# A change to a kernel

A Trainium2 kernel in Tile. Each change is traced through the code before it is run; then its result is given, and at the end why.

## The inputs

From the reference program:

~~~python
kernel_name = 'mk_macaron_d1_jaxref_r4_9d5a06'
~~~

The reference program's inputs, by name, type and shape:

~~~text
L0_attn_x: float32 [4, 1024, 256]
L0_attn_lnq_s: float32 [256]
L0_attn_lnq_b: float32 [256]
L0_attn_Wq: float32 [256, 1024]
L0_attn_bq: float32 [1024]
L0_attn_lnk_s: float32 [256]
L0_attn_lnk_b: float32 [256]
L0_attn_Wk: float32 [256, 1024]
L0_attn_bk: float32 [1024]
L0_attn_lnv_s: float32 [256]
L0_attn_lnv_b: float32 [256]
L0_attn_Wv: float32 [256, 1024]
L0_attn_bv: float32 [1024]
L0_attn_Wo: float32 [1024, 256]
L0_attn_bo: float32 [256]
L0_attn_lnm_s: float32 [256]
L0_attn_lnm_b: float32 [256]
L0_attn_W1: float32 [256, 512]
L0_attn_b1: float32 [512]
L0_attn_W2: float32 [512, 256]
L0_attn_b2: float32 [256]
L0_ffn_gate_W: float32 [256, 8]
L0_ffn_W1: float32 [8, 256, 128]
L0_ffn_b1: float32 [8, 128]
L0_ffn_W2: float32 [8, 128, 256]
L0_ffn_b2: float32 [8, 256]
L0_ffn_Ws1: float32 [256, 128]
L0_ffn_bs1: float32 [128]
L0_ffn_Ws2: float32 [128, 256]
L0_ffn_bs2: float32 [256]
L0_ffn_route_scale: float32 []
~~~

## The kernel

This version passes the check below.

~~~python
import math
from itertools import chain
import concourse.bass as bass
import concourse.tile as tile
from concourse import mybir, bass_isa
from concourse.masks import make_identity
F32 = mybir.dt.float32
F16 = mybir.dt.float16
BF16 = mybir.dt.bfloat16
I32 = mybir.dt.int32
AF = mybir.ActivationFunctionType
ALU = mybir.AluOpType
AX = mybir.AxisListType
PSUM = bass.MemoryType.PSUM
P = 128
D = 256
S = 1024
NT = S // P
H = 16
HD = 64
NPAIR = H // 2
E = 8
HID = 128
MH = 512
EPS = 1e-5
CX = 4.0
CQK = 8.0
AQK = CX * CQK
CV = 8.0
AV = CX * CV
CWO = 32.0
CW1 = 32.0
CG = 16.0
CW2 = 32.0
SEXP = 1.0 / (16.0 * AQK * AQK)
CM = 1024.0
LOGP = math.log(1024.0)
FILL = 0.85
JOBS = (0.75,)
GP = 4
BLD = 2
BU = 2
BH = 1
BAT = 3
PR = (0, 0, 0)
XP = 1
AP_ = 1
BWO = 1
PLO = 8
HACT = (0, 0, 1)
NPT = 3
BPT = 2
BPK = 4
LT = 1
LV = 5
class Job:
    def __init__(self, prep, comp):
        self.prep, self.comp, self.done = prep, comp, False
class Kernel:
    def __init__(self, tc, a, nb):
        self.tc, self.nc, self.a, self.nb = tc, tc.nc, a, nb
        self.n = 0
        self.fill, self.owed = [], 0.0
        self.jobs, self.job, self.job_owed = [], None, 0.0
    def tile(self, pool, shape, dt, tag, **kw):
        self.n += 1
        return pool.tile(shape, dt, tag=tag, name=f"{tag}_{self.n}", **kw)
    def S_(self):
        return self.tile(self.psS, [P, 1024], F32, "S")
    def C_(self):
        return self.tile(self.psC, [P, 512], F32, "C")
    def F_(self):
        return self.tile(self.psF, [P, 512], F32, "F")
    def run(self):
        tc = self.tc
        with tc.tile_pool(name="const", bufs=1) as self.cp, \
             tc.tile_pool(name="main", bufs=1) as self.mp, \
             tc.tile_pool(name="dram", bufs=1, space=bass.MemoryType.DRAM) as self.dp, \
             tc.tile_pool(name="psS", bufs=2, space=PSUM) as self.psS, \
             tc.tile_pool(name="psA", bufs=1, space=PSUM) as self.psA, \
             tc.tile_pool(name="psF", bufs=2, space=PSUM) as self.psF, \
             tc.tile_pool(name="psC", bufs=1, space=PSUM) as self.psC:
            self.x1d = [self.tile(self.dp, [S, D], F32, f"x1d{b}") for b in range(self.nb)]
            self.gd = self.tile(self.dp, [2 * self.nb, E, S], F32, "gd")
            self.av = self.psA.tile([P, 4, P], F32, tag="av", name="av")
            self.xa, self.h, self.ln1, self.late = {}, {}, {}, []
            with tc.tile_pool(name="setup", bufs=3) as self.sp:
                x0 = {i: self.load_x(0, i) for i in range(2)}
                self.setup_ffn()
                first, rest = self.front(0, x0), self.setup_attention()
                self.jobs += first
                while not first[-1].done:
                    self.job_step()
                self.finish(rest)
                self.add_bo()
            with tc.tile_pool(name="att", bufs=1) as self.ap:
                self.attention()
                self.drain()
                self.finish_jobs(self.jobs[:])
    def push(self, rank, g):
        at = len(self.fill)
        while at and self.fill[at - 1][0] > rank:
            at -= 1
        self.fill.insert(at, (rank, g))
        return g
    def pump(self, budget, job_budget):
        self.owed += budget
        while self.owed > 0 and self.fill:
            self.step()
        self.owed = min(self.owed, 1.0)
        self.job_owed += job_budget
        while self.job_owed > 0 and (self.job or self.jobs):
            self.job_step()
        self.job_owed = min(self.job_owed, 1.0)
    def step(self):
        item = self.fill[0]
        c = next(item[1], None)
        if c is None:
            self.fill.remove(item)
        else:
            self.owed -= c
    def job_step(self):
        if self.job is None:
            self.job = self.jobs.pop(0)
            for _ in self.job.prep:
                pass
        c = next(self.job.comp, None)
        if c is None:
            self.job.done, self.job = True, None
        else:
            self.job_owed -= c
            if self.jobs:
                next(self.jobs[0].prep, None)
    def drain(self, g=None):
        while self.fill and (g is None or any(x[1] is g for x in self.fill)):
            self.step()
    def finish_jobs(self, jobs):
        while not all(j.done for j in jobs):
            self.job_step()
    def finish(self, g):
        for _ in g:
            pass
    def split_w(self, src, scale, col, name, width):
        nc = self.nc
        C = src.shape[1]
        if name is None:
            hi = self.tile(self.sp, [P, C, width], F16, "sph", bufs=2)
            lo = self.tile(self.sp, [P, C, width], F16, "spl", bufs=2)
        else:
            hi = self.cp.tile([P, C, width], F16, tag=name + "h", name=name + "h")
            lo = self.cp.tile([P, C, width], F16, tag=name + "l", name=name + "l")
        def go():
            for c in range(C):
                if col is not None:
                    nc.vector.tensor_scalar(src[:, c, :], src[:, c, :], col[:, c:c + 1], scale, ALU.mult, ALU.mult)
                    nc.scalar.copy(hi[:, c, :], src[:, c, :])
                    nc.vector.tensor_tensor(lo[:, c, :], src[:, c, :], hi[:, c, :], ALU.subtract)
                else:
                    nc.scalar.mul(hi[:, c, :], src[:, c, :], scale)
                    nc.vector.scalar_tensor_tensor(lo[:, c, :], src[:, c, :], scale, hi[:, c, :],
                                                   ALU.mult, ALU.subtract)
                yield 0
        return hi, lo, go()
    def split_to(self, src, scale, col, dram, at):
        C, width = src.shape[1:]
        hi, lo, g = self.split_w(src, scale, col, None, width)
        yield from g
        for i, t in enumerate((hi, lo)):
            self.nc.sync.dma_start(dram[i, :, at:at + C * width].rearrange("p (c n) -> p c n", c=C), t[:])
    def split_now(self, *args):
        hi, lo, g = self.split_w(*args)
        for _ in g:
            pass
        return hi, lo
    def cols(self, ap, n, name):
        t = self.cp.tile([P, n], F32, tag=name, name=name)
        self.nc.sync.dma_start(t[:], ap.rearrange("(c p) -> p c", p=P), allow_slow_non_contiguous=True)
        return t
    def load_w(self, ap, c, width):
        t = self.tile(self.sp, [P, c, width], F32, "wload")
        self.nc.sync.dma_start(t[:], ap.rearrange("(c p) n -> p c n", p=P))
        return t
    def bias_cols(self, w, bcol, scale, base, name):
        nc = self.nc
        n = base.shape[1]
        out = self.cp.tile([P, n], F32, tag=name, name=name)
        ps = self.av[:, 0, :]
        for i in range(n):
            for kc in range(2):
                nc.tensor.matmul(ps[:, i:i + 1], w[:, kc, i * P:(i + 1) * P], bcol[:, kc:kc + 1],
                                 start=(kc == 0), stop=(kc == 1))
        nc.vector.tensor_tensor(out[:], ps[:, :n], base[:], ALU.add)
        nc.vector.tensor_scalar(out[:], out[:], scale, None, ALU.mult)
        return out
    def row_bcast(self, ap, n, name):
        t = self.cp.tile([P, n], F32, tag=name, name=name)
        self.nc.sync.dma_start(t[:], ap.rearrange("(o n) -> o n", o=1).broadcast_to([P, n]))
        return t
    def setup_ffn(self):
        nc, a, cp = self.nc, self.a, self.cp
        self.ident = cp.tile([P, P], F32, tag="ident", name="ident")
        make_identity(nc, self.ident[:])
        gw = self.tile(self.sp, [P, 2, E], F32, "gwl", bufs=1)
        nc.sync.dma_start(gw[:], a["gW"].rearrange("(c p) n -> p c n", p=P))
        self.rs = self.row_bcast(a["rs"], 1, "rs")
        wf = self.tile(self.sp, [P, E + 1, 512], F32, "wf", bufs=1)
        for kc in range(2):
            nc.sync.dma_start(wf[:, :E, kc * HID:(kc + 1) * HID],
                              a["W1f"][:, kc * P:(kc + 1) * P, :].rearrange("e p h -> p e h"))
            nc.sync.dma_start(wf[:, E, kc * HID:(kc + 1) * HID], a["Ws1"][kc * P:(kc + 1) * P, :])
        self.b1 = cp.tile([P, E + 1], F32, tag="b1f", name="b1f")
        nc.sync.dma_start(self.b1[:, :E], a["b1f"].rearrange("e p -> p e"), allow_slow_non_contiguous=True)
        nc.sync.dma_start(self.b1[:, E:], a["bs1"].rearrange("(p o) -> p o", o=1), allow_slow_non_contiguous=True)
        nc.sync.dma_start(wf[:, :E, 2 * HID:], a["W2f"].rearrange("e p n -> p e n"))
        nc.sync.dma_start(wf[:, E, 2 * HID:], a["Ws2"])
        b2 = self.tile(self.sp, [E + 1, 1, D], F32, "b2f", bufs=1)
        nc.sync.dma_start(b2[:E, 0, :], a["b2f"])
        nc.sync.dma_start(b2[E:E + 1, 0, :], a["bs2"].rearrange("(o n) -> o n", o=1))
        self.gw = self.split_now(gw, CW1, None, "gw", E)
        self.wfs = cp.tile([P, E + 1, 2, 512], F16, tag="wfs", name="wfs")
        for e in range(E + 1):
            nc.scalar.mul(self.wfs[:, e, 0, :], wf[:, e, :], CW1)
            nc.vector.scalar_tensor_tensor(self.wfs[:, e, 1, :], wf[:, e, :], CW1, self.wfs[:, e, 0, :],
                                           ALU.mult, ALU.subtract)
        self.b2h = cp.tile([E + 1, D], F16, tag="b2h", name="b2h")
        self.b2l = cp.tile([E + 1, D], F16, tag="b2l", name="b2l")
        nc.scalar.mul(self.b2h[:], b2[:, 0, :], CW2)
        nc.vector.scalar_tensor_tensor(self.b2l[:], b2[:, 0, :], CW2, self.b2h[:], ALU.mult, ALU.subtract)
        self.rank = cp.tile([P, NT, E], F32, tag="rank", name="rank")
        nc.gpsimd.iota(self.rank[:], [[0, NT], [-1, E]], base=E, channel_multiplier=0,
                       allow_small_or_imprecise_dtypes=True)
        self.gth = cp.tile([E + 1, S], F16, tag="gth", name="gth")
        self.gtl = cp.tile([E + 1, S], F16, tag="gtl", name="gtl")
        nc.gpsimd.memset(self.gth[:], CG)
        nc.gpsimd.memset(self.gtl[:], 0.0)
    def setup_attention(self):
        nc, a, cp = self.nc, self.a, self.cp
        self.mk = cp.tile([1, 2, P], F16, tag="mk", name="mk")
        nc.gpsimd.memset(self.mk[:], 0.0)
        nc.gpsimd.memset(self.mk[:, 0, P - 1:P], -999.0)
        nc.gpsimd.memset(self.mk[:, 1, 0:1], 1.0 / SEXP)
        self.V = []
        for i in range(2):
            t = cp.tile([P, NT, 2, 129], F16, tag=f"V{i}", name=f"V{i}")
            nc.gpsimd.memset(t[:, :, :, 64:65], 1.0)
            self.V.append(t)
        yield 0
        self.wqd = self.tile(self.dp, [NPAIR, P, 3, 2, 2, P], F16, "wqd")
        self.bqkv = []
        for i, n in enumerate("qkv"):
            s = self.cols(a[f"ln{n}_s"], 2, f"ln{n}s")
            bc = self.cols(a[f"ln{n}_b"], 2, f"ln{n}b")
            base = self.cols(a[f"b{n}"], NPAIR, f"b{n}base")
            w = self.load_w(a[f"W{n}"], 2, H * HD)
            bias = self.bias_cols(w, bc, AQK if i < 2 else AV, base, f"bias{n}")
            yield 0
            hi, lo, g = self.split_w(w, CQK if i < 2 else CV, s, None, H * HD)
            yield from g
            for l, t in enumerate((hi, lo)):
                for kc in range(2):
                    nc.sync.dma_start(self.wqd[:, :, i, l, kc].rearrange("c p n -> p c n"),
                                      t[:, kc].rearrange("p (c n) -> p c n", c=NPAIR))
            self.bqkv.append(bias)
        self.wod = self.tile(self.dp, [2, P, 8 * D], F16, "wod")
        w = self.load_w(a["Wo"], 8, D)
        self.bo = self.row_bcast(a["bo"], D, "bo")
        bv = self.tile(self.sp, [P, NPAIR, P], F32, "bvb", bufs=1)
        nc.vector.tensor_copy(bv[:], self.bqkv[2][:].unsqueeze(2).to_broadcast([P, NPAIR, P]))
        ps = self.av[:, 2:4, :].rearrange("p a b -> p (a b)")
        for c in range(NPAIR):
            nc.tensor.matmul(ps, bv[:, c, :], w[:, c, :], start=(c == 0), stop=(c == NPAIR - 1))
        nc.vector.scalar_tensor_tensor(self.bo[:], ps, 1.0 / AV, self.bo[:], ALU.mult, ALU.add)
        yield from self.split_to(w, CWO, None, self.wod, 0)
        s = self.cols(a["lnm_s"], 2, "lnms")
        bc = self.cols(a["lnm_b"], 2, "lnmb")
        base = self.cols(a["b1"], 4, "b1base")
        w = self.load_w(a["W1"], 2, MH)
        self.mb1 = self.bias_cols(w, bc, 1.0, base, "mb1")
        hi, lo, g = self.split_w(w, CW1, s, "mw1", MH)
        yield from g
        self.mw1 = hi, lo
        w = self.load_w(a["W2"], 4, D)
        hi, lo, g = self.split_w(w, CW2, None, "mw2", D)
        yield from g
        self.mw2 = hi, lo
        self.mb2 = self.row_bcast(a["b2"], D, "mb2")
    def stats(self, x, mv, r, twice=False):
        nc = self.nc
        for t in range(4):
            st = self.tile(self.mp, [P, 6], F32, "bst", bufs=2)
            nc.vector.bn_stats(st[:], x[:, t, :])
            nc.vector.bn_aggr(mv[:, t, :], st[:])
            if t % 2:
                yield 0
        k = 2 if twice else 1
        v = self.tile(self.mp, [P, 4, 2], F32, "var", bufs=2)[:, :, :k]
        nc.vector.tensor_scalar(v[:, :, 0], mv[:, :, 1], EPS, None, ALU.add)
        if twice:
            nc.vector.scalar_tensor_tensor(v[:, :, 1], v[:, :, 0], EPS, mv[:, :, 1], ALU.mult, ALU.add)
        o = r[:, :, :k]
        u = self.tile(self.mp, [P, 4, 2], F32, "rsq", bufs=2)[:, :, :k]
        nc.vector.tensor_scalar(o.bitcast(I32), v.bitcast(I32), 1, None, ALU.logical_shift_right)
        nc.vector.tensor_scalar(o.bitcast(I32), o.bitcast(I32), -1, 0x5f3759df, ALU.mult, ALU.add)
        for _ in range(3):
            nc.vector.tensor_tensor(u, o, o, ALU.mult)
            nc.vector.scalar_tensor_tensor(u, u, -0.5, v, ALU.mult, ALU.mult)
            nc.vector.scalar_tensor_tensor(o, u, 1.5, o, ALU.add, ALU.mult)
        nc.vector.tensor_scalar(o[:, :, k - 1], o[:, :, k - 1], CX, None, ALU.mult)
        yield 0
    def ln_tiles(self, name, bufs=2):
        return (self.tile(self.mp, [P, 4, 2], F32, name + "mv", bufs=bufs),
                self.tile(self.mp, [P, 4, 2], F32, name + "r", bufs=bufs))
    def transposed(self, x, mv, r, xt, dma):
        nc = self.nc
        for g in range(0, 4, 2):
            xn = self.tile(self.mp, [P, 2, D], F32, "ld", bufs=BLD)
            for t in range(2):
                i = g + t
                nc.vector.tensor_scalar(xn[:, t, :], x[:, i, :], mv[:, i, 0:1], r[:, i:i + 1],
                                        ALU.subtract, ALU.mult)
            if dma:
                st = self.tile(self.mp, [P, 2, 2, D], F16, "xs", bufs=2)
                nc.scalar.copy(st[:, :, 0], xn[:])
                (nc.gpsimd if XP else nc.vector).tensor_tensor(st[:, :, 1], xn[:], st[:, :, 0], ALU.subtract)
                nc.sync.dma_start_transpose(xt[:, g:g + 2].rearrange("p t i c -> p (t i) c"),
                                            st[:].rearrange("p t i c -> p (t i c)"))
            else:
                ps = self.F_()
                pv = ps[:].rearrange("p (t k c) -> p t k c", t=2, k=2)
                for t in range(2):
                    for kc in range(2):
                        nc.tensor.transpose(pv[:, t, kc, :], xn[:, t, kc * P:(kc + 1) * P], self.ident[:])
                nc.scalar.copy(xt[:, g:g + 2, 0:2, :], pv)
                nc.vector.tensor_tensor(xt[:, g:g + 2, 2:4, :], pv, xt[:, g:g + 2, 0:2, :], ALU.subtract)
            yield 0
    def half_tile(self):
        return self.tile(self.mp, [P, 4, 4, P], F16, "xF", bufs=2)
    def mm3(self, out, wh, wl, xh, xl, first=True, last=True):
        mm = self.nc.tensor.matmul
        mm(out, wh, xh, start=first, stop=False)
        mm(out, wh, xl, start=False, stop=False)
        mm(out, wl, xh, start=False, stop=last)
    def router(self, xt, slot, half):
        nc, wk = self.nc, self.mp
        gh, gl = self.gw
        n = 4
        ps = self.F_()
        for t in range(n):
            o = ps[:, t * E:(t + 1) * E]
            for kc in range(2):
                self.mm3(o, xt[:, t, kc, :], xt[:, t, 2 + kc, :], gh[:, kc, :], gl[:, kc, :],
                         first=(kc == 0), last=(kc == 1))
        def new(tag):
            return self.tile(wk, [P, n, E], F32, tag)[:]
        def new1(tag):
            return self.tile(wk, [P, n], F32, tag)[:]
        rank = self.rank[:, :n]
        sc = new("sc")
        nc.scalar.activation(sc, ps[:, :n * E].rearrange("p (t e) -> p t e", e=E), AF.Exp, scale=-1.0 / (CX * CW1))
        nc.vector.tensor_scalar(sc, sc, 1.0, None, ALU.add)
        nc.vector.reciprocal(sc, sc)
        nc.vector.tensor_scalar(sc, sc, self.rs[:], None, ALU.mult)
        yield 0
        tops, ones = [], []
        cur = sc
        for i in range(2):
            m = new1(f"top{i}")
            nc.vector.tensor_reduce(m, cur, AX.X, ALU.max)
            eq = new("eq")
            nc.vector.tensor_tensor(eq, cur, m.unsqueeze(2).to_broadcast([P, n, E]), ALU.is_equal)
            nc.vector.tensor_tensor(eq, eq, rank, ALU.mult)
            f = new1("first")
            nc.vector.tensor_reduce(f, eq, AX.X, ALU.max)
            oh = new(f"oh{i}")
            nc.vector.tensor_tensor(oh, rank, f.unsqueeze(2).to_broadcast([P, n, E]), ALU.is_equal)
            tops.append(m)
            ones.append(oh)
            if i == 0:
                nxt = new("sc2")
                nc.vector.scalar_tensor_tensor(nxt, oh, -1e30, sc, ALU.mult, ALU.add)
                cur = nxt
            yield 0
        den = new1("den")
        nc.vector.tensor_tensor(den, tops[0], tops[1], ALU.add)
        nc.vector.reciprocal(den, den)
        nc.vector.tensor_scalar(den, den, CG, None, ALU.mult)
        g = new("gates")
        for i in range(2):
            nc.vector.tensor_tensor(tops[i], tops[i], den, ALU.mult)
            nc.vector.tensor_tensor(ones[i], ones[i], tops[i].unsqueeze(2).to_broadcast([P, n, E]), ALU.mult)
        nc.vector.tensor_tensor(g, ones[0], ones[1], ALU.add)
        yield 0
        gt = self.tile(wk, [E, 512], F32, "ld", bufs=BLD)
        ps = self.F_()
        for t in range(4):
            nc.tensor.transpose(ps[:E, t * P:(t + 1) * P], g[:, t, :], self.ident[:])
        o = slice(half * 512, half * 512 + 512)
        nc.scalar.copy(gt[:], ps[:E, :])
        nc.sync.dma_start(self.gd[slot, :, o], gt[:])
        nc.scalar.copy(self.gth[:E, o], gt[:])
        nc.vector.tensor_tensor(self.gtl[:E, o], gt[:], self.gth[:E, o], ALU.subtract)
        yield 0
    def ffn(self, x, slot, half, burst, before=None, after=None):
        nc, wk = self.nc, self.mp
        mm = nc.tensor.matmul
        xt = None
        def prep():
            nonlocal xt
            mv, r = self.ln_tiles("f")
            yield from self.stats(x(), mv, r)
            xt = self.half_tile()
            yield from self.transposed(x(), mv, r[:, :, 0], xt, not burst)
            yield from self.router(xt, slot, half)
        def first(q, out):
            qs = slice(half * 512 + q * 256, half * 512 + q * 256 + 256)
            u = self.tile(wk, [P, E + 1, 256], F32, "u", bufs=BU)
            ts = slice(q * 2, q * 2 + 2)
            for es in ((0, 1, 2, 3), (4, 5, 6, 7), (8,)) if burst else ((0, 1), (2, 3), (4, 5), (6, 7), (8,)):
                ps = self.S_() if burst else self.F_()
                for i, e in enumerate(es):
                    o = ps[:, i * 256:i * 256 + 256]
                    for kc in range(2):
                        ks = slice(kc * HID, (kc + 1) * HID)
                        self.mm3(o.rearrange("p (t c) -> p t c", t=2), self.wfs[:, e, 0, ks], self.wfs[:, e, 1, ks],
                                 xt[:, ts, kc, :], xt[:, ts, 2 + kc, :], first=(kc == 0), last=(kc == 1))
                    nc.scalar.activation(u[:, e, :], o, AF.Gelu if burst else AF.Identity, bias=self.b1[:, e:e + 1],
                                         scale=1.0 / (CX * CW1))
                yield 0.65 * len(es)
            if not burst:
                nc.scalar.activation(u[:], u[:], AF.Gelu)
            hp = self.tile(wk, [P, 2, E + 1, 256], F16, "hp", bufs=BH)
            for g in range(4):
                es = slice(g * 2, g * 2 + 2)
                gb = self.tile(wk, [P, 2, 256], F32, "gb", bufs=2)
                nc.sync.dma_start(gb[:], self.gd[slot, es, qs].unsqueeze(0).broadcast_to([P, 2, 256]))
                (nc.gpsimd if g < GP else nc.vector).tensor_tensor(u[:, es], u[:, es], gb[:], ALU.mult)
                nc.scalar.copy(hp[:, 0, es], u[:, es])
                nc.vector.tensor_tensor(hp[:, 1, es], u[:, es], hp[:, 0, es], ALU.subtract)
                yield 0
            nc.scalar.mul(hp[:, 0, E], u[:, E], CG)
            nc.vector.scalar_tensor_tensor(hp[:, 1, E], u[:, E], CG, hp[:, 0, E], ALU.mult, ALU.subtract)
            out.append(hp)
            yield 0
        def second(q, hp):
            acc = self.C_()
            for e in range(E + 1):
                wh, wl = self.wfs[:, e, 0, 256:], self.wfs[:, e, 1, 256:]
                for t in range(2):
                    ts = slice(t * P, (t + 1) * P)
                    o = acc[:, t * D:(t + 1) * D]
                    mm(o, hp[:, 0, e, ts], wh, start=(e == 0 and t == 0), stop=False, skip_group_check=True)
                    mm(o, hp[:, 0, e, ts], wl, start=False, stop=False, skip_group_check=True)
                    mm(o, hp[:, 1, e, ts], wh, start=False, stop=False, skip_group_check=True)
                    if e == E:
                        tg = slice(half * 512 + q * 256 + t * P, half * 512 + q * 256 + (t + 1) * P)
                        mm(o, self.gth[:, tg], self.b2h[:], start=False, stop=False, skip_group_check=True)
                        mm(o, self.gth[:, tg], self.b2l[:], start=False, stop=False, skip_group_check=True)
                        mm(o, self.gtl[:, tg], self.b2h[:], start=False, stop=True, skip_group_check=True)
                yield 0.65
            xs = x()[:, q * 2:q * 2 + 2, :].rearrange("p t d -> p (t d)")
            nc.vector.scalar_tensor_tensor(xs, acc[:], 0.5 / (CG * CW2), xs, ALU.mult, ALU.add)
        def comp():
            hid = []
            yield from first(0, hid)
            yield from first(1, hid)
            yield from second(0, hid[0])
            yield from second(1, hid[1])
            yield from after()
        return Job(prep(), comp())
    def half_of(self, a, half):
        return a[half * 512:half * 512 + 512].rearrange("(t p) d -> p t d", p=P)
    def load_x(self, b, half):
        x = self.tile(self.mp, [P, 4, D], F32, "x", bufs=2)
        self.nc.sync.dma_start(x[:], self.half_of(self.a["x"][b], half))
        return x
    def front(self, b, xs=None):
        nc = self.nc
        self.ln1[b] = []
        xs = xs or {}
        def job(half):
            def x():
                if half not in xs:
                    xs[half] = self.load_x(b, half)
                return xs[half]
            def after():
                nc.sync.dma_start(self.half_of(self.x1d[b], half), x()[:])
                ln = self.ln_tiles("a", 6)
                self.ln1[b].append(ln)
                yield from self.stats(x(), *ln, True)
                if b == 0:
                    yield from self.front_ln(b, half, x())
            return self.ffn(x, 2 * b, half, b == 0, after=after)
        return [job(0), job(1)]
    def front_ln(self, b, half, x=None):
        nc, mp = self.nc, self.mp
        if half == 0:
            self.h[b] = self.tile(mp, [P, NT, D], F32, "h", bufs=2)
            self.xa[b] = self.tile(mp, [P, NT, 4, P], F16, "xA")
        hs = slice(half * 4, half * 4 + 4)
        h, xa = self.h[b][:, hs], self.xa[b][:, hs]
        if x is None:
            x = h
            nc.sync.dma_start(h, self.half_of(self.x1d[b], half))
        mv, r = self.ln1[b][half]
        yield from self.transposed(x, mv, r[:, :, 1], xa, b > 0)
        for t in range(4):
            nc.vector.tensor_scalar(h[:, t, :], x[:, t, :], mv[:, t, 0:1], r[:, t, 0:1], ALU.subtract, ALU.mult)
        self.late.append(h)
        if b:
            self.add_bo()
        yield 0
    def add_bo(self):
        for h in self.late:
            self.nc.gpsimd.tensor_tensor(h, h, self.bo[:].unsqueeze(1).to_broadcast([P, 4, D]), ALU.add)
        self.late = []
    def project_qk(self, b, p):
        nc = self.nc
        xa = self.xa[b]
        w = self.tile(self.mp, [P, 3, 2, 2, P], F16, "wq", bufs=2)
        nc.sync.dma_start(w[:], self.wqd[p])
        self.wq[b, p] = w
        st = self.staged[b, p] = []
        for i in range(2):
            wh, wl, bias = w[:, i, 0], w[:, i, 1], self.bqkv[i]
            hi = self.tile(self.ap, [P, S], F16, "qk"[i] + "hi", bufs=2 - i)
            lo = self.tile(self.ap, [P, S], F16, "qk"[i] + "lo", bufs=1 + i)
            for g in range(2):
                o = slice(g * 512, g * 512 + 512)
                ps = self.F_()
                for kc in range(2):
                    self.mm3(ps[:].rearrange("p (t c) -> p t c", t=4), wh[:, kc], wl[:, kc],
                             xa[:, g * 4:g * 4 + 4, kc, :], xa[:, g * 4:g * 4 + 4, 2 + kc, :],
                             first=(kc == 0), last=(kc == 1))
                nc.scalar.activation(hi[:, o], ps[:], AF.Identity, bias=bias[:, p:p + 1], scale=1.0)
                nc.vector.scalar_tensor_tensor(lo[:, o], ps[:], bias[:, p:p + 1], hi[:, o], ALU.add, ALU.subtract)
                yield 1.3
            st += [hi, lo]
    def stack(self, b, p, j):
        dma = self.nc.sync.dma_start
        qh, ql, kh, kl = self.staged[b, p]
        r = slice(j * 64, j * 64 + 64)
        A = self.tile(self.ap, [P, S], F16, "A", bufs=2)
        C = self.tile(self.ap, [P, S], F16, "C", bufs=2)
        dma(A[0:64, :], qh[r, :])
        dma(A[64:128, :], ql[r, :])
        dma(C[0:64, :], kh[r, :])
        dma(C[64:128, :], kh[r, :])
        self.stacks[b, p, j] = A, C, qh[r, :], kl[r, :]
    def project_v(self, b, p):
        nc = self.nc
        xa = self.xa[b]
        V = self.V[(b * NPAIR + p) % 2]
        w = self.wq.pop((b, p))
        wh, wl = w[:, 2, 0], w[:, 2, 1]
        for g in range(2):
            ps = self.F_()
            for t in range(4):
                for kc in range(2):
                    self.mm3(ps[:, t * P:(t + 1) * P], xa[:, g * 4 + t, kc, :], xa[:, g * 4 + t, 2 + kc, :], wh[:, kc], wl[:, kc],
                             first=(kc == 0), last=(kc == 1))
            src = ps[:].rearrange("p (t j d) -> p t j d", t=4, j=2)
            vs = V[:, g * 4:g * 4 + 4]
            nc.scalar.copy(vs[:, :, :, 0:64], src)
            nc.vector.tensor_tensor(vs[:, :, :, 65:129], src, vs[:, :, :, 0:64], ALU.subtract)
            yield 1.4
    def att_transposed(self, b, p, att):
        nc = self.nc
        st = self.tile(self.ap, [P, 2, S], F16, "pk", bufs=BPK)
        av = att[:].rearrange("p t d -> p (t d)")
        nc.scalar.copy(st[:, 0], av)
        (nc.gpsimd if AP_ else nc.vector).tensor_tensor(st[:, 1], av, st[:, 0], ALU.subtract)
        aT = self.tile(self.ap, [P, 2, S], F16, "aT", bufs=BAT)
        nc.sync.dma_start_transpose(aT[:].rearrange("p i (t c) -> p (i t) c", c=P), st[:].rearrange("p i k -> p (i k)"))
        self.aT[b, p] = aT[:, 0], aT[:, 1]
        yield 0.3
    def scores(self, i):
        nc, ap = self.nc, self.ap
        mm = nc.tensor.matmul
        b, p, j, t = self.chunks[i]
        A, C, qh, kl = self.stacks[b, p, j]
        qs = slice(t * P, (t + 1) * P)
        ps = self.S_()
        for h in range(2):
            mm(ps[:, h * 512:h * 512 + 512], A[:, qs], C[:, h * 512:h * 512 + 512], start=True, stop=False,
               skip_group_check=True)
        if t == 0:
            mm(ps[:, S - P:], self.mk[:, 1, :], self.mk[:, 0, :], start=False, stop=False, skip_group_check=True)
        for h in range(2):
            mm(ps[:, h * 512:h * 512 + 512], qh[:, qs], kl[:, h * 512:h * 512 + 512], start=False, stop=True,
               skip_group_check=True)
        mx = self.tile(ap, [P, 2], F32, "mx", bufs=4)
        nc.vector.tensor_reduce(mx[:, 0:1], ps[:], AX.X, ALU.max)
        nc.scalar.activation(mx[:, 1:2], mx[:, 0:1], AF.Copy, scale=-SEXP, bias=LOGP)
        pt = self.tile(ap, [P, S], F32, "pt", bufs=BPT)
        nc.scalar.activation(pt[:], ps[:], AF.Exp, bias=mx[:, 1:2], scale=SEXP)
        self.live[i] = pt
    def turned(self, i):
        nc = self.nc
        pt = self.live[i]
        pk = self.tile(self.ap, [P, 2, S], F16, "pk", bufs=BPK)
        if HACT[i % len(HACT)]:
            nc.scalar.copy(pk[:, 0], pt[:])
        else:
            nc.vector.tensor_copy(pk[:, 0], pt[:])
        s = PLO * P
        if PLO:
            nc.gpsimd.tensor_tensor(pk[:, 1, :s], pt[:, :s], pk[:, 0, :s], ALU.subtract)
        if PLO < NT:
            nc.vector.tensor_tensor(pk[:, 1, s:], pt[:, s:], pk[:, 0, s:], ALU.subtract)
        pT = self.tile(self.ap, [P, 2 * NT, P], F16, "pT", bufs=NPT)
        nc.sync.dma_start_transpose(pT[:], pk[:].rearrange("p i k -> p (i k)"))
        self.live[i] = pT
    def values(self, i):
        nc, ap = self.nc, self.ap
        mm = nc.tensor.matmul
        b, p, j, t = self.chunks[i]
        pT = self.live.pop(i)
        V = self.V[(b * NPAIR + p) % 2]
        o = self.av[:, t % 4, :]
        for k in range(NT):
            vhi = V[:, k, j, 0:65]
            mm(o[:, 0:65], pT[:, k, :], vhi, start=(k == 0), stop=False, skip_group_check=True)
            mm(o[:, 0:64], pT[:, k, :], V[:, k, j, 65:129], start=False, stop=False, skip_group_check=True)
            mm(o[:, 0:65], pT[:, NT + k, :], vhi, start=False, stop=(k == NT - 1), skip_group_check=True)
        if t == 0 and j == 0:
            self.att[b, p] = self.tile(ap, [P, NT, P], F32, "at")
        if t % 2:
            w = self.av[:, t % 4 - 1:t % 4 + 1, :]
            rc = self.tile(ap, [P, 2], F32, "rc", bufs=2)
            nc.vector.reciprocal(rc[:], w[:, :, 64])
            nc.vector.tensor_tensor(self.att[b, p][:, t - 1:t + 1, j * 64:j * 64 + 64], w[:, :, 0:64],
                                    rc[:].unsqueeze(2).to_broadcast([P, 2, 64]), ALU.mult)
    def attention(self):
        self.staged, self.stacks, self.aT, self.live, self.att, self.wq = {}, {}, {}, {}, {}, {}
        self.chunks = [(b, p, j, t) for b in range(self.nb) for p in range(NPAIR) for j in range(2)
                       for t in range(NT)]
        N = len(self.chunks)
        self.finish(self.project_qk(0, 0))
        self.finish(self.project_v(0, 0))
        self.stack(0, 0, 0)
        fronts, backs = {}, {}
        for k in range(1, min(3, self.nb)):
            fronts[k] = self.front(k)
            self.jobs += fronts[k]
        for i in range(N + LV):
            if i < N:
                b, p, j, t = self.chunks[i]
                nxt = (b, p + 1) if p + 1 < NPAIR else (b + 1, 0)
                more = nxt[0] < self.nb
                if j == 0 and t == 0:
                    if p + 1 == NPAIR and more:
                        self.finish_jobs(fronts[b + 1])
                        if b - 1 in backs:
                            self.finish_jobs(backs[b - 1])
                        self.push(1, self.front_ln(b + 1, 0))
                        self.push(1, self.front_ln(b + 1, 1))
                    if more:
                        qk = self.push(1, self.project_qk(*nxt))
                if j == 0 and t == 1:
                    self.stack(b, p, 1)
                if j == 0 and t == 6 and more:
                    pv = self.push(3, self.project_v(*nxt))
                if j == 1 and t == 2 and more:
                    self.drain(qk)
                    self.stack(*nxt, 0)
                if j == 1 and t == NT - 1 and more:
                    self.drain(pv)
            if 0 <= i - LT < N:
                with self.tc.high_priority(offset=PR[0]):
                    self.turned(i - LT)
            if i < N:
                with self.tc.high_priority(offset=PR[1]):
                    self.scores(i)
            self.pump(FILL, JOBS[b % len(JOBS)])
            if 0 <= i - LV < N:
                b, p, j, t = self.chunks[i - LV]
                with self.tc.high_priority(offset=PR[2]):
                    self.values(i - LV)
                if t == NT - 1 and j == 1:
                    self.push(2, self.att_transposed(b, p, self.att.pop((b, p))))
                    if p % 2:
                        self.push(2, self.outproj(b, p - 1))
                    if p == NPAIR - 1:
                        backs[b] = self.back(b)
                        self.push(2, self.queue(backs[b]))
                        if b + 3 < self.nb:
                            fronts[b + 3] = self.front(b + 3)
                            self.push(2, self.queue(fronts[b + 3]))
    def outproj(self, b, p):
        nc, mp = self.nc, self.mp
        h = self.h[b]
        w = self.tile(mp, [P, 2, 2, D], F16, "wo", bufs=BWO)
        nc.sync.dma_start(w[:], self.wod[:, :, p * D:p * D + 2 * D].rearrange("i p (c n) -> p i c n", c=2))
        aT = [self.aT.pop((b, p + c)) for c in range(2)]
        for g in range(4):
            ps = self.F_()
            for t in range(2):
                ts = slice((g * 2 + t) * P, (g * 2 + t + 1) * P)
                for c in range(2):
                    self.mm3(ps[:, t * D:(t + 1) * D], aT[c][0][:, ts], aT[c][1][:, ts], w[:, 0, c], w[:, 1, c],
                             first=(c == 0), last=(c == 1))
                yield 0.65
            hv = h[:, g * 2:g * 2 + 2, :].rearrange("p t d -> p (t d)")
            nc.vector.scalar_tensor_tensor(hv, ps[:], 1.0 / (AV * CWO), hv, ALU.mult, ALU.add)
    def queue(self, jobs):
        self.jobs += jobs
        yield 0
    def back(self, b):
        nc, mp = self.nc, self.mp
        h = self.h[b]
        burst = b == self.nb - 1
        def half_h(half):
            return lambda: h[:, half * 4:half * 4 + 4]
        def after(half):
            nc.sync.dma_start(self.half_of(self.a["out"][b], half), half_h(half)())
            yield 0
        return ([self.mlp(b, half, half_h(half)(), burst) for half in range(2)] +
                [self.ffn(half_h(half), 2 * b + 1, half, burst, after=lambda half=half: after(half))
                 for half in range(2)])
    def mlp(self, b, half, h, burst):
        nc, mp = self.nc, self.mp
        w1h, w1l = self.mw1
        w2h, w2l = self.mw2
        xt = None
        def prep():
            nonlocal xt
            mv, r = self.ln_tiles("f")
            yield from self.stats(h, mv, r)
            xt = self.half_tile()
            yield from self.transposed(h, mv, r[:, :, 0], xt, not burst)
            for g in range(0, 4, 2):
                y = self.tile(mp, [P, 2, D], F32, "ld", bufs=BLD)
                nc.sync.dma_start(y[:], self.half_of(self.x1d[b], half)[:, g:g + 2])
                hv = h[:, g:g + 2, :]
                nc.gpsimd.tensor_tensor(hv, hv, y[:], ALU.add)
                nc.gpsimd.tensor_tensor(hv, hv, self.mb2[:].unsqueeze(1).to_broadcast([P, 2, D]), ALU.add)
                yield 0
        def first(q, out):
            ts = slice(q * 2, q * 2 + 2)
            u = self.tile(mp, [P, E + 1, 256], F32, "u", bufs=BU)
            for g in range(2):
                ps = self.F_()
                for i in range(2):
                    c = g * 2 + i
                    cs = slice(c * P, (c + 1) * P)
                    o = ps[:, i * 256:i * 256 + 256]
                    for kc in range(2):
                        self.mm3(o.rearrange("p (t c) -> p t c", t=2), w1h[:, kc, cs], w1l[:, kc, cs],
                                 xt[:, ts, kc, :], xt[:, ts, 2 + kc, :], first=(kc == 0), last=(kc == 1))
                    nc.scalar.activation(u[:, c, :], o, AF.Gelu_apprx_tanh if burst else AF.Identity,
                                         bias=self.mb1[:, c:c + 1], scale=1.0 / (CX * CW1))
                yield 1.3
            if not burst:
                nc.scalar.activation(u[:, :4], u[:, :4], AF.Gelu_apprx_tanh)
            hp = self.tile(mp, [P, 2, E + 1, 256], F16, "hp", bufs=BH)
            nc.scalar.mul(hp[:, 0, :4], u[:, :4], CG)
            nc.vector.scalar_tensor_tensor(hp[:, 1, :4], u[:, :4], CG, hp[:, 0, :4], ALU.mult, ALU.subtract)
            out.append(hp)
            yield 0
        def second(q, hp):
            acc = self.C_()
            for t in range(2):
                ts = slice(t * P, (t + 1) * P)
                for c in range(4):
                    self.mm3(acc[:, t * D:(t + 1) * D], hp[:, 0, c, ts], hp[:, 1, c, ts], w2h[:, c, :], w2l[:, c, :],
                             first=(c == 0), last=(c == 3))
                yield 1.3
            hv = h[:, q * 2:q * 2 + 2, :].rearrange("p t d -> p (t d)")
            nc.vector.scalar_tensor_tensor(hv, acc[:], 1.0 / (CG * CW2), hv, ALU.mult, ALU.add)
        def comp():
            hid = []
            yield from first(0, hid)
            yield from first(1, hid)
            yield from second(0, hid[0])
            yield from second(1, hid[1])
        return Job(prep(), comp())
_MAP = {"x": "L0_attn_x", "gW": "L0_ffn_gate_W", "W1f": "L0_ffn_W1", "b1f": "L0_ffn_b1", "W2f": "L0_ffn_W2",
        "b2f": "L0_ffn_b2", "Ws1": "L0_ffn_Ws1", "bs1": "L0_ffn_bs1", "Ws2": "L0_ffn_Ws2", "bs2": "L0_ffn_bs2",
        "rs": "L0_ffn_route_scale"}
for _n in ("lnq_s", "lnq_b", "Wq", "bq", "lnk_s", "lnk_b", "Wk", "bk", "lnv_s", "lnv_b", "Wv", "bv", "Wo", "bo",
           "lnm_s", "lnm_b", "W1", "b1", "W2", "b2"):
    _MAP[_n] = "L0_attn_" + _n
def kernel(**inputs):
    import numpy as _np
    import concourse.bacc as _bacc
    from concourse.bass_utils import run_bass_kernel_spmd as _run
    nc = _bacc.Bacc("TRN2", target_bir_lowering=False, num_devices=1)
    arrays, aps = {}, {}
    for short, name in _MAP.items():
        v = _np.ascontiguousarray(inputs[name])
        if v.ndim == 0:
            v = v.reshape(1)
        arrays[f"in_{name}_dram"] = v
        aps[short] = nc.dram_tensor(f"in_{name}_dram", v.shape, mybir.dt.from_np(v.dtype), kind="ExternalInput").ap()
    shape = arrays["in_L0_attn_x_dram"].shape
    aps["out"] = nc.dram_tensor("out_0_dram", shape, F32, kind="ExternalOutput").ap()
    with tile.TileContext(nc, schedule_with_timeline_sim=True) as tc:
        Kernel(tc, aps, shape[0]).run()
    r = _run(nc, [arrays], core_ids=[0])
    return r.results[0]["out_0_dram"]
~~~

## The check

Each version is built for the chip and then run in the instruction-level simulator with its race detector on. The run must end, and the outputs must be finite and agree with the reference within bounds. A version can fail by a data race, a semaphore race, a deadlock, NaN or inf, wrong values, a read of memory that it has not written, or a refusal by the build. The simulator fills memory that was never written with NaN and refuses most reads of bytes that still belong to an earlier tile. Tile gives a tile its slot at its first write; tiles of one tag take their slots in the order in which the code first writes them, while other ready work may be reordered; a deadlock over slots is found when the kernel is built.

## Change 1, to the kernel above

~~~diff
--- before.py
+++ after.py
@@ -35,6 +35,7 @@
 SEXP = 1.0 / (16.0 * AQK * AQK)
 CM = 1024.0
 LOGP = math.log(1024.0)
+EV = 0
 FILL = 0.85
 JOBS = (0.75,)
 GP = 4
@@ -54,14 +55,15 @@
 LT = 1
 LV = 5
 class Job:
-    def __init__(self, prep, comp):
-        self.prep, self.comp, self.done = prep, comp, False
+    def __init__(self, quarters, prep, first, gate, second, after=None, dep=None):
+        self.quarters, self.prep, self.first, self.gate, self.second = quarters, prep, first, gate, second
+        self.after, self.dep, self.done = after, dep, False
 class Kernel:
     def __init__(self, tc, a, nb):
         self.tc, self.nc, self.a, self.nb = tc, tc.nc, a, nb
         self.n = 0
         self.fill, self.owed = [], 0.0
-        self.jobs, self.job, self.job_owed = [], None, 0.0
+        self.jobs, self.job_owed, self.runner, self.idle = [], 0.0, self.run_jobs(), True
     def tile(self, pool, shape, dt, tag, **kw):
         self.n += 1
         return pool.tile(shape, dt, tag=tag, name=f"{tag}_{self.n}", **kw)
@@ -89,14 +91,14 @@
                 self.setup_ffn()
                 first, rest = self.front(0, x0), self.setup_attention()
                 self.jobs += first
-                while not first[-1].done:
-                    self.job_step()
+                self.finish_jobs(first)
                 self.finish(rest)
                 self.add_bo()
             with tc.tile_pool(name="att", bufs=1) as self.ap:
                 self.attention()
                 self.drain()
                 self.finish_jobs(self.jobs[:])
+                self.finish_jobs(self.last)
     def push(self, rank, g):
         at = len(self.fill)
         while at and self.fill[at - 1][0] > rank:
@@ -109,7 +111,7 @@
             self.step()
         self.owed = min(self.owed, 1.0)
         self.job_owed += job_budget
-        while self.job_owed > 0 and (self.job or self.jobs):
+        while self.job_owed > 0 and not (self.idle and not self.jobs):
             self.job_step()
         self.job_owed = min(self.job_owed, 1.0)
     def step(self):
@@ -120,17 +122,46 @@
         else:
             self.owed -= c
     def job_step(self):
-        if self.job is None:
-            self.job = self.jobs.pop(0)
-            for _ in self.job.prep:
+        self.job_owed -= next(self.runner)
+    def run_jobs(self):
+        pend, cur = [], None
+        def prep_next():
+            if not (pend and pend[0][0] is not cur) and self.jobs and (self.jobs[0].dep is None or self.jobs[0].dep.done):
+                next(self.jobs[0].prep, None)
+        def flush():
+            while pend:
+                job, q, g = pend[0]
+                for c in g:
+                    prep_next()
+                    yield c
+                if q == job.quarters[-1]:
+                    for c in job.after() if job.after else ():
+                        yield c
+                    job.done = True
+                pend.pop()
+        while True:
+            if not self.jobs:
+                yield from flush()
+                self.idle = True
+                while not self.jobs:
+                    yield 0
+            self.idle = False
+            job = cur = self.jobs.pop(0)
+            if job.dep and not job.dep.done:
+                yield from flush()
+            for _ in job.prep:
                 pass
-        c = next(self.job.comp, None)
-        if c is None:
-            self.job.done, self.job = True, None
-        else:
-            self.job_owed -= c
-            if self.jobs:
-                next(self.jobs[0].prep, None)
+            for q in job.quarters:
+                u = self.tile(self.mp, [P, E + 1, 256], F32, "u", bufs=BU)
+                for c in job.first(q, u):
+                    prep_next()
+                    yield c
+                yield from flush()
+                hp = self.tile(self.mp, [P, 2, E + 1, 256], F16, "hp", bufs=BH)
+                for c in job.gate(q, u, hp):
+                    prep_next()
+                    yield c
+                pend.append((job, q, job.second(q, hp)))
     def drain(self, g=None):
         while self.fill and (g is None or any(x[1] is g for x in self.fill)):
             self.step()
@@ -400,7 +431,7 @@
         nc.scalar.copy(self.gth[:E, o], gt[:])
         nc.vector.tensor_tensor(self.gtl[:E, o], gt[:], self.gth[:E, o], ALU.subtract)
         yield 0
-    def ffn(self, x, slot, half, burst, before=None, after=None):
+    def ffn(self, x, slot, half, burst, after, dep=None):
         nc, wk = self.nc, self.mp
         mm = nc.tensor.matmul
         xt = None
@@ -411,9 +442,7 @@
             xt = self.half_tile()
             yield from self.transposed(x(), mv, r[:, :, 0], xt, not burst)
             yield from self.router(xt, slot, half)
-        def first(q, out):
-            qs = slice(half * 512 + q * 256, half * 512 + q * 256 + 256)
-            u = self.tile(wk, [P, E + 1, 256], F32, "u", bufs=BU)
+        def first(q, u):
             ts = slice(q * 2, q * 2 + 2)
             for es in ((0, 1, 2, 3), (4, 5, 6, 7), (8,)) if burst else ((0, 1), (2, 3), (4, 5), (6, 7), (8,)):
                 ps = self.S_() if burst else self.F_()
@@ -423,12 +452,17 @@
                         ks = slice(kc * HID, (kc + 1) * HID)
                         self.mm3(o.rearrange("p (t c) -> p t c", t=2), self.wfs[:, e, 0, ks], self.wfs[:, e, 1, ks],
                                  xt[:, ts, kc, :], xt[:, ts, 2 + kc, :], first=(kc == 0), last=(kc == 1))
-                    nc.scalar.activation(u[:, e, :], o, AF.Gelu if burst else AF.Identity, bias=self.b1[:, e:e + 1],
-                                         scale=1.0 / (CX * CW1))
+                    if burst or e >= EV:
+                        nc.scalar.activation(u[:, e, :], o, AF.Gelu if burst else AF.Identity,
+                                             bias=self.b1[:, e:e + 1], scale=1.0 / (CX * CW1))
+                    else:
+                        nc.vector.tensor_scalar(u[:, e, :], o, 1.0 / (CX * CW1), self.b1[:, e:e + 1],
+                                                ALU.mult, ALU.add)
                 yield 0.65 * len(es)
             if not burst:
                 nc.scalar.activation(u[:], u[:], AF.Gelu)
-            hp = self.tile(wk, [P, 2, E + 1, 256], F16, "hp", bufs=BH)
+        def gate(q, u, hp):
+            qs = slice(half * 512 + q * 256, half * 512 + q * 256 + 256)
             for g in range(4):
                 es = slice(g * 2, g * 2 + 2)
                 gb = self.tile(wk, [P, 2, 256], F32, "gb", bufs=2)
@@ -439,7 +473,6 @@
                 yield 0
             nc.scalar.mul(hp[:, 0, E], u[:, E], CG)
             nc.vector.scalar_tensor_tensor(hp[:, 1, E], u[:, E], CG, hp[:, 0, E], ALU.mult, ALU.subtract)
-            out.append(hp)
             yield 0
         def second(q, hp):
             acc = self.C_()
@@ -459,14 +492,7 @@
                 yield 0.65
             xs = x()[:, q * 2:q * 2 + 2, :].rearrange("p t d -> p (t d)")
             nc.vector.scalar_tensor_tensor(xs, acc[:], 0.5 / (CG * CW2), xs, ALU.mult, ALU.add)
-        def comp():
-            hid = []
-            yield from first(0, hid)
-            yield from first(1, hid)
-            yield from second(0, hid[0])
-            yield from second(1, hid[1])
-            yield from after()
-        return Job(prep(), comp())
+        return Job(range(2), prep(), first, gate, second, after, dep)
     def half_of(self, a, half):
         return a[half * 512:half * 512 + 512].rearrange("(t p) d -> p t d", p=P)
     def load_x(self, b, half):
@@ -714,9 +740,10 @@
         def after(half):
             nc.sync.dma_start(self.half_of(self.a["out"][b], half), half_h(half)())
             yield 0
-        return ([self.mlp(b, half, half_h(half)(), burst) for half in range(2)] +
-                [self.ffn(half_h(half), 2 * b + 1, half, burst, after=lambda half=half: after(half))
-                 for half in range(2)])
+        m = [self.mlp(b, half, half_h(half)(), burst) for half in range(2)]
+        self.last = [self.ffn(half_h(half), 2 * b + 1, half, burst, lambda half=half: after(half), m[half])
+                     for half in range(2)]
+        return m + self.last
     def mlp(self, b, half, h, burst):
         nc, mp = self.nc, self.mp
         w1h, w1l = self.mw1
@@ -735,9 +762,8 @@
                 nc.gpsimd.tensor_tensor(hv, hv, y[:], ALU.add)
                 nc.gpsimd.tensor_tensor(hv, hv, self.mb2[:].unsqueeze(1).to_broadcast([P, 2, D]), ALU.add)
                 yield 0
-        def first(q, out):
+        def first(q, u):
             ts = slice(q * 2, q * 2 + 2)
-            u = self.tile(mp, [P, E + 1, 256], F32, "u", bufs=BU)
             for g in range(2):
                 ps = self.F_()
                 for i in range(2):
@@ -752,10 +778,9 @@
                 yield 1.3
             if not burst:
                 nc.scalar.activation(u[:, :4], u[:, :4], AF.Gelu_apprx_tanh)
-            hp = self.tile(mp, [P, 2, E + 1, 256], F16, "hp", bufs=BH)
+        def gate(q, u, hp):
             nc.scalar.mul(hp[:, 0, :4], u[:, :4], CG)
             nc.vector.scalar_tensor_tensor(hp[:, 1, :4], u[:, :4], CG, hp[:, 0, :4], ALU.mult, ALU.subtract)
-            out.append(hp)
             yield 0
         def second(q, hp):
             acc = self.C_()
@@ -767,13 +792,7 @@
                 yield 1.3
             hv = h[:, q * 2:q * 2 + 2, :].rearrange("p t d -> p (t d)")
             nc.vector.scalar_tensor_tensor(hv, acc[:], 1.0 / (CG * CW2), hv, ALU.mult, ALU.add)
-        def comp():
-            hid = []
-            yield from first(0, hid)
-            yield from first(1, hid)
-            yield from second(0, hid[0])
-            yield from second(1, hid[1])
-        return Job(prep(), comp())
+        return Job(range(2), prep(), first, gate, second)
 _MAP = {"x": "L0_attn_x", "gW": "L0_ffn_gate_W", "W1f": "L0_ffn_W1", "b1f": "L0_ffn_b1", "W2f": "L0_ffn_W2",
         "b2f": "L0_ffn_b2", "Ws1": "L0_ffn_Ws1", "bs1": "L0_ffn_bs1", "Ws2": "L0_ffn_Ws2", "bs2": "L0_ffn_bs2",
         "rs": "L0_ffn_route_scale"}
~~~

### Trace

1. The hunks in order.
- `EV = 0` is a new constant.
- `Job` now holds quarters, prep, first, gate, second, after and dep.
- `Kernel` drops `self.job` and gains `self.runner` and `self.idle`.
- `run` uses `finish_jobs(first)` and ends with `finish_jobs(self.last)`.
- `pump` gets a new loop condition.
- `job_step` advances `run_jobs`, which allocates tags "u" (BU=2) and "hp" (BH=1) and delays each `second` by one quarter.
- `ffn` and `mlp` are split into first, gate and second. The "u" and "hp" shapes are unchanged.
- `back` adds deps and `self.last`.
No pool, bank count or shape grows, so no space sum is needed.

2. Are all names bound? `self.job` appeared only in `pump`, `job_step` and `__init__`, all rewritten. `qs` moved into `gate`, its only reader. `second` uses `half`, `q` and `x()`. `front` still passes `after=after`, and `before` had no user. In `back` the lambda binds `half=half`, and `m[half]` is the matching mlp. `first`, `gate` and `second` each contain a yield, so each is a generator. `run_jobs()` in `__init__` runs nothing until the first `next`. Every name resolves.

3. The new vector branch: `if burst or e >= EV` with EV=0 is true for e=0..8, so `tensor_scalar` from PSUM is never emitted. The arithmetic is as before.

4. First trips, front(0), jobs A (half 0) and B (half 1).
- The runner pops A and drains its prep. q=0: u0, `first(0)`, flush with `pend` empty, hp0, `gate(0)`, then pend=[(A,0)].
- q=1: u1, `first(1)`, flush emits `second(0)`, then hp1, `gate(1)`, pend=[(A,1)].
- B is popped and its prep finished. q=0: u2, `first(0)`, then flush emits A's `second(1)` and A's `after`, sets `A.done` and pops.
- At the end `self.jobs` is empty, so flush emits B's last second and after.
The loop in `finish_jobs` then sees both done; the runner's extra step yields 0.

5. Can the single "hp" slot lock? hp1's first write comes after `second(0)` in the code, so the reader that frees the slot is earlier. u2 needs u0 freed by `gate(0)`, which is earlier too. "C" has one buffer and is opened by one `second` at a time, since `pend` never exceeds one entry: flush always precedes the append. The F tiles of `first` are drained by activations into u, whose slot waits only on earlier gates. Each of these slot edges points backwards in code order, so no cycle forms among them. In the earlier form, the second hp of a job waited on a `second` later in the code.

6. Does the postponed `second` outlive its "x" tile (bufs=2)? A's `second(1)` writes `xs` of A while B is current, so A and B hold both slots. A third x would come from C's prep. `prep_next` tests `not (pend and pend[0][0] is not cur)`: while A is pending and cur is B, it does nothing. During `after` no prep is called at all. C's load is therefore emitted after A's last access, which is in `after`. For "xF" (bufs=2), A's `first(1)` is already emitted when C's prep can begin. Both counts hold.

7. Is `gth`/`gtl` overwritten before a late `second` reads it? This is the sharpest question, since these are not rotated tiles. `router` writes columns `half*512..+512`; a pending `second(1)` reads the same half of its own job. The queue runs front halves 0,1; front 0,1; then mlp0, mlp1, ffn0, ffn1; then front 0,1. Adjacent ffn jobs always differ in half: ffn1 is followed by half 0. Half 1 of front(2) pending under mlp0 is flushed in mlp0's q=0, and ffn0's router comes later. A prep two jobs ahead with the same half is stopped by the same test in `prep_next`. The write always follows the reads in code, so Tile orders it.

8. Does an ffn of `back` read `h` before mlp's add? `second` of mlp0, q=1, is emitted inside mlp1's q=0, after `first(0)`. ffn0's prep can start early only if `self.jobs[0].dep.done`, and `m[0].done` is set when that generator ends. For ffn1, m[1] is flushed in ffn0's q=0; until then `prep_next` is blocked twice over. When ffn0 is popped its dep m[0] is done, and the pending m[1] touches only the other half of `h`. If a dep were open, `if job.dep and not job.dep.done` flushes before the prep. So LN statistics see the final `h`.

9. Does any reader outside the runner come too early? `front_ln(b + 1)` follows `finish_jobs(fronts[b + 1])`; `done` is set only after `after()` has emitted the `x1d` store and the "a" statistics. `finish_jobs(backs[b - 1])` likewise waits for the `out` DMA before `h` takes its slot of two. For batch 0, `front_ln` runs within `after`, so `self.late` holds both halves before `add_bo`, and `bo` is loaded by `finish(rest)` first.

10. Can `pump` or `finish_jobs` spin? The runner yields 0 forever only when idle with no jobs, and `not (self.idle and not self.jobs)` stops `pump` there. If jobs arrive during an idle flush, `idle` is set True but the inner loop is skipped and it becomes False. At the end, `drain()` runs `queue(backs[nb-1])`, `finish_jobs(self.jobs[:])` finishes what is queued, and `finish_jobs(self.last)` covers any already popped. FIFO order completes earlier jobs. No endless loop remains.

11. Can a partly run prep mix with `after` on single-buffer tags? A partial prep of a next job can exist when jobs arrive during an idle flush. Router tags "sc" and "eq" belong only to preps, and one prep is active at a time. `stats` writes and consumes "bst", and later "var" and "rsq", between yields; "f" and "a" tags differ. Nothing clashes.

12. The burst branch takes `S_()` tiles. Batch 0 runs before `attention`. The final `back` is pushed at i=N+LV-1, after that trip's `pump`, so its jobs run after all scores. Within `gate`, the `gd` read follows the router's DMA in code, and Tile tracks the DRAM tile. The order of multiplications into `u` and the split into hp are unchanged, so values match.

13. Weighing: no fault was found. The riskiest access is the delayed `second` reading `gth` and `x` while another job's prep runs. It is closed by `if not (pend and pend[0][0] is not cur)` together with the alternating halves. A small residue is left for scheduler behaviour outside the printed lines. The forecast is that the version passes.

Verdict before the run: it passes the check (chance of passing: 88 in 100).

### Result

The version passed the check.

## Why change 1 passed

A near version deadlocked:

~~~text
DeadlockException: Deadlock detected!
Tile x_827_5984 (needed by I-5985, InstDMACopy from kernel.py::497) is waiting for a slot of tag 'x' of pool 'main' (bufs=2); all of that tag's slots are held by x_581_4327, x_612_4459.
Tile wo_1268_9133 (needed by I-9134, InstDMACopy from kernel.py::716) is waiting for a slot of tag 'wo' of pool 'main' (bufs=1); all of that tag's slots are held by wo_970_7000.
Tile wq_1227_8876 (needed by I-8877, InstDMACopy from kernel.py::543) is waiting for a slot of tag 'wq' of pool 'main' (bufs=2); all of that tag's slots are held by wq_1121_8112, wq_929_6701.
[cut]
~~~

From that version to this one (the hunks that bear on the fault; 9 others are left out):

~~~diff
--- before.py
+++ after.py
@@ -125,11 +125,11 @@
         self.job_owed -= next(self.runner)
     def run_jobs(self):
-        pend = []
+        pend, cur = [], None
         def prep_next():
-            if self.jobs and (self.jobs[0].dep is None or self.jobs[0].dep.done):
+            if not (pend and pend[0][0] is not cur) and self.jobs and (self.jobs[0].dep is None or self.jobs[0].dep.done):
                 next(self.jobs[0].prep, None)
         def flush():
             while pend:
-                job, q, g = pend.pop()
+                job, q, g = pend[0]
                 for c in g:
                     prep_next()
@@ -139,4 +139,5 @@
                         yield c
                     job.done = True
+                pend.pop()
         while True:
             if not self.jobs:
@@ -146,5 +147,5 @@
                     yield 0
             self.idle = False
-            job = self.jobs.pop(0)
+            job = cur = self.jobs.pop(0)
             if job.dep and not job.dep.done:
                 yield from flush()
~~~

The easiest break is the "x" tag with two slots once `second` lags into the next job. With A pending and B current, both slots hold x tiles, and A still needs its own for `second(1)`, the `x1d` store and `stats`. The guard `if not (pend and pend[0][0] is not cur)` stops C's prep then. It works only because `flush` reads `pend[0]` and pops at the end, and because `job = cur = self.jobs.pop(0)` names the current job.

The near version tested only `dep`, and `job, q, g = pend.pop()` emptied `pend` at once. C's prep could therefore run beside B's `first(0)` and A's delayed `second`. The message fits: x_827_5984 waits on tag 'x' (bufs=2), held by x_581_4327 and x_612_4459.

Mere lateness of the reader need not lock, since Tile may reorder ready work. The likely closure is the stated rule that tiles of one tag are first written in code order. C's `stats` claims "bst" before A's `after` does, but waits for C's x; A's x is released only after A's `stats`. The printed message names no "bst" tile and is cut. The 'wo' and 'wq' waits are likely downstream. The deadlock was found at build time.

On a chip. No chip run of this version is shown, and a pass in the simulator leaves that open.

The trace in hindsight. Step 6 decided it: it counted A's and B's x tiles against bufs=2, named C's load as the third, and closed it with the `prep_next` test that the near version lacked. The trace did not spell out how a late x release becomes a cycle through the shared "bst" order; step 11 looked at "bst" only in this version, where C's x load follows A's `after`. The pass settles, for the check, step 13's residue about scheduler behaviour and its worry over `gth` and `x`.

To carry over. When a job's last reads are postponed into the next job, count the live tiles of each tag against its bufs while a third job's prefetch may start. Then check whether the postponed work claims any tag that the prefetch claims earlier in code.
